# Look-ahead distance of the residual stage in a hand-synchronised five-engine graph-layer pipeline

A Trainium2 kernel in raw Bass, reviewed for correctness before it was run.

## The reference

~~~python
import numpy as np
import jax
import jax.numpy as jnp
def _softmax(x, axis=-1):
    return jax.nn.softmax(x, axis=axis)
def _gelu(x):
    return jax.nn.gelu(x, approximate=True)
def _silu(x):
    return jax.nn.silu(x)
def _sigmoid(x):
    return jax.nn.sigmoid(x)
def _layernorm(x, axis=-1, eps=1e-5):
    m = jnp.mean(x, axis=axis, keepdims=True)
    v = jnp.var(x, axis=axis, keepdims=True)
    return (x - m) / jnp.sqrt(v + eps)
def _scatter_add(tgt, idx, src, axis=0):
    return tgt.at[idx].add(src)
def _segment_sum(src, seg, n):
    return jax.ops.segment_sum(src, seg, n)
kernel_name = 'mk_adj_preln_d2_adj_512_28f7ba'
def setup_inputs(seed: int = 0):
    np.random.seed(seed)
    _w = jnp.asarray
    def _rec_inputs():
        import jax
        import jax.numpy as jnp
        _gk = jax.random.key(seed)
        x = -0.001547 + 1.001 * jax.random.normal(jax.random.fold_in(_gk, 1), (128, 128, 512), jnp.float32)
        _w = (1.0 + jnp.arange(128, dtype=jnp.float32)) ** -0.5
        _w = _w / _w.mean()
        _pij = jnp.clip(0.125 * _w[:, None] * _w[None, :], 0.0, 1.0)
        _a = jax.random.uniform(jax.random.fold_in(_gk, 2), (128, 128)) < _pij
        _a = jnp.logical_or(_a, jnp.swapaxes(_a, -1, -2))
        _a = jnp.logical_or(_a, jnp.eye(128, dtype=bool))
        _af = _a.astype(jnp.float32)
        _af = _af * jax.random.uniform(jax.random.fold_in(_gk, 3), (128, 128), jnp.float32, 0.05, 0.237401)
        adj = _af
        return x, adj
    x, adj = _rec_inputs()
    def _L0_gnn_setup():
        import jax, jax.numpy as jnp
        import numpy as np
        key = jax.random.key(seed)
        k1, k2, k3, k4 = jax.random.split(key, 4)
        B, D, N = (4, 128, 512)
        scale = 1.0 / np.sqrt(2 * D)
        x = jax.random.normal(k1, (B, D, N), dtype=jnp.float32)
        W1 = jax.random.normal(k2, (D, D), dtype=jnp.float32) * scale
        W2 = jax.random.normal(k3, (D, D), dtype=jnp.float32) * scale
        b = jax.random.normal(k4, (D,), dtype=jnp.float32) * scale
        return {'x': x, 'W1': W1, 'W2': W2, 'b': b}
    _L0_gnn_all = _L0_gnn_setup()
    _L0_gnn_in = {k: v for k, v in _L0_gnn_all.items() if k in ('b', )}
    del _L0_gnn_all
    def _L1_gnn_setup():
        import jax, jax.numpy as jnp
        import numpy as np
        B, N, D = (4, 2048, 512)
        H, HD = (8, 64)
        key = jax.random.key(seed)
        ks = jax.random.split(key, 6)
        x = jax.random.normal(ks[0], (B, N, D), dtype=jnp.float32)
        adj = (jax.random.uniform(ks[1], (N, N)) < 0.1).astype(jnp.float32)
        adj = jnp.maximum(adj, jnp.eye(N, dtype=jnp.float32))
        s = 0.02
        Wq = jax.random.normal(ks[2], (D, H * HD), dtype=jnp.float32) * s
        Wk = jax.random.normal(ks[3], (D, H * HD), dtype=jnp.float32) * s
        Wv = jax.random.normal(ks[4], (D, H * HD), dtype=jnp.float32) * s
        bq = jnp.zeros((H * HD,), dtype=jnp.float32)
        bk = jnp.zeros((H * HD,), dtype=jnp.float32)
        bv = jnp.zeros((H * HD,), dtype=jnp.float32)
        return {'x': x, 'adj': adj, 'Wq': Wq, 'bq': bq, 'Wk': Wk, 'bk': bk, 'Wv': Wv, 'bv': bv}
    _L1_gnn_all = _L1_gnn_setup()
    _L1_gnn_in = {k: v for k, v in _L1_gnn_all.items() if k in ('Wq', 'bq', 'Wk', 'bk', 'Wv', 'bv', )}
    del _L1_gnn_all
    return {
        "x": x,
        "adj": adj,
        "L0_gnn_b": _L0_gnn_in["b"],
        "L1_gnn_Wq": _L1_gnn_in["Wq"],
        "L1_gnn_bq": _L1_gnn_in["bq"],
        "L1_gnn_Wk": _L1_gnn_in["Wk"],
        "L1_gnn_bk": _L1_gnn_in["bk"],
        "L1_gnn_Wv": _L1_gnn_in["Wv"],
        "L1_gnn_bv": _L1_gnn_in["bv"],
    }
def reference(x, adj, L0_gnn_b, L1_gnn_Wq, L1_gnn_bq, L1_gnn_Wk, L1_gnn_bk, L1_gnn_Wv, L1_gnn_bv):
    import jax
    import jax.numpy as jnp
    def _L0_gnn_ref(x, W1, W2, b):
        import jax, jax.numpy as jnp
        import numpy as np
        A = jnp.einsum('od,bdn->bon', W1, x)
        C = jnp.einsum('od,bdn->bon', W2, x) + b[None, :, None]
        pre = A[:, :, None, :] + (C - A)[:, :, :, None]
        out = jnp.max(jax.nn.relu(pre), axis=-1)
        return out
    def _L1_gnn_ref(x, adj, Wq, bq, Wk, bk, Wv, bv):
        import jax, jax.numpy as jnp
        import numpy as np
        B, N, D = (4, 2048, 512)
        H, HD = (8, 64)
        b, n, _ = x.shape
        q = (x @ Wq + bq).reshape(b, n, H, HD)
        k = (x @ Wk + bk).reshape(b, n, H, HD)
        v = (x @ Wv + bv).reshape(b, n, H, HD)
        scores = jnp.einsum('bihd,bjhd->bhij', q, k) / jnp.sqrt(jnp.float32(HD))
        mask = jnp.where(adj == 0, jnp.float32(-1000000000.0), jnp.float32(0.0))
        scores = scores + mask[None, None, :, :]
        weights = jax.nn.softmax(scores, axis=-1)
        out = jnp.einsum('bhij,bjhd->bihd', weights, v)
        return out.reshape(b, n, H * HD)
    h = jnp.maximum(_layernorm(x, axis=-1), 0.0)
    x = x + _L0_gnn_ref(h, adj, adj, L0_gnn_b)
    h = jnp.maximum(_layernorm(x, axis=-1), 0.0)
    x = x + _L1_gnn_ref(h, adj, L1_gnn_Wq, L1_gnn_bq, L1_gnn_Wk, L1_gnn_bk, L1_gnn_Wv, L1_gnn_bv)
    return x
_drawn_inputs = setup_inputs
def setup_inputs(seed=0):
    import zlib
    import numpy as np
    out = dict(_drawn_inputs(seed))
    spreads = {'L1_gnn_bq': (0.0, 0.8), 'L1_gnn_bk': (0.0, 0.8), 'L1_gnn_bv': (0.0, 0.302)}
    factors = {'L0_gnn_b': 3.242, 'L1_gnn_Wq': 8.0, 'L1_gnn_Wk': 8.0}
    for name, (base, spread) in spreads.items():
        noise = np.random.default_rng([zlib.crc32(name.encode()), seed]).standard_normal(out[name].shape)
        drawn = base * np.exp(spread * noise) if base else spread * noise
        out[name] = jnp.asarray(drawn.astype(out[name].dtype))
    for name, factor in factors.items():
        out[name] = (out[name] * factor).astype(out[name].dtype)
    return out
~~~

## The kernel before

This version deadlocked:

~~~text
DeadlockException: Deadlock detected!
simulate(): machine quiescent with 24 timeline(s) still parked — deadlock:
  core 0 I-1314: parked on SemWait { wait: SyncWait { sync_type: semaphore, id: 126, ant_name: Some("norm_done"), wait_mode: sem_ge_imm, wait_value: Some(13), wait_reg: None }, receive_overhead_ns: 4 }
  core 0 I-2012: parked on SemWait { wait: SyncWait { sync_type: semaphore, id: 130, ant_name: Some("t_ready"), wait_mode: sem_ge_imm, wait_value: Some(12), wait_reg: None }, receive_overhead_ns: 7 }
  core 0 I-2014: parked on DeviceAcquire { device: Engine { engine: DVE, component: WAIT_STAGE }, role: OTHER, parts: DeviceParts { mask: 65535, mode: 0 } }
  core 0 I-2016: parked on DeviceAcquire { device: Engine { engine: DVE, component: WAIT_STAGE }, role: OTHER, parts: DeviceParts { mask: 65535, mode: 0 } }
  core 0 I-2018: parked on DeviceAcquire { device: Engine { engine: DVE, component: WAIT_STAGE }, role: OTHER, parts: DeviceParts { mask: 65535, mode: 0 } }
  core 0 I-3144: parked on DeviceAcquire { device: Engine { engine: PE, component: WAIT_STAGE }, role: OTHER, parts: DeviceParts { mask: 65535, mode: 0 } }
  core 0 I-3144: parked on SemWait { wait: SyncWait { sync_type: semaphore, id: 129, ant_name: Some("h_rest_done"), wait_mode: sem_ge_imm, wait_value: Some(12), wait_reg: None }, receive_overhead_ns: 29 }
  core 0 I-3145: parked on DeviceAcquire { device: Engine { engine: PE, component: WAIT_STAGE }, role: OTHER, parts: DeviceParts { mask: 65535, mode: 0 } }
[cut]
~~~

~~~python
from contextlib import ExitStack
import numpy as np
import concourse.bass as bass
from concourse import mybir
ALU = mybir.AluOpType
ACT = mybir.ActivationFunctionType
F32 = mybir.dt.float32
F16 = mybir.dt.float16
U32 = mybir.dt.uint32
AX = mybir.AxisListType
P = 128
H, HD = 8, 64
GROUP = 4
RING = 8
H_SCALE = 2.0 ** 11
W_SCALE = 2.0 ** 14
P_SCALE = 2.0 ** -21
BIAS_SHARE = 2.0 ** -8
EXP_BITS = 0x7F800000
LOAD_AHEAD, MOMENTS_AHEAD, NORM_AHEAD, PREP_AHEAD, X1_AHEAD = 8, 6, 5, 4, 2
ATTN_BEHIND, OUT_BEHIND = 5, 6
def graph_layers(nc, x, adj, b0, wq, bq, wk, bk, wv, bv, out):
    B, N, D = x.shape
    assert N == P and D == H * HD and B % (2 * GROUP) == 0
    KC = D // P
    VW = HD + 1
    VP = HD + 2
    with ExitStack() as ctx:
        def sb(name, shape, dt=F32):
            return ctx.enter_context(nc.sbuf_tensor(name, shape, dt))
        def ps(name, shape, dt=F32):
            return ctx.enter_context(nc.psum_tensor(name, shape, dt))
        def sem(name):
            return ctx.enter_context(nc.semaphore(name))
        ident = sb("ident", [P, P])
        ident16 = sb("ident16", [P, P], F16)
        ones = sb("ones", [P, P])
        adj_sb = sb("adj_sb", [P, P])
        mask8 = sb("mask8", [P, P])
        adjT = sb("adjT", [P, 2, P], F16)
        w_raw = sb("w_raw", [P, 3, KC, D])
        w16 = sb("w16", [P, 3, 2, KC, D], F16)
        bqk = sb("bqk", [P, 2, KC])
        b0_col = sb("b0_col", [P, 1])
        bv_rows = sb("bv_rows", [P, D])
        peak = sb("peak", [P, 4])
        peak_all = sb("peak_all", [P, 4])
        peak_min = sb("peak_min", [P, 4])
        pow2 = sb("pow2", [P, 4])
        pow2_inv = sb("pow2_inv", [P, 4])
        pow2_inv15 = sb("pow2_inv15", [P, 4])
        pow2_invx = sb("pow2_invx", [P, 4])
        up = sb("up", [P, 4])
        down = sb("down", [P, 4])
        undo = sb("undo", [P, 3])
        redo = sb("redo", [P, 2])
        score_scale = sb("score_scale", [P, 1])
        bqk_peak = sb("bqk_peak", [P, 2])
        w_peak = sb("w_peak", [P, 2])
        bqk_up = sb("bqk_up", [P, 2, KC])
        minus_half = sb("minus_half", [P, 1])
        eps = sb("eps", [P, 1])
        plus_minus = sb("plus_minus", [P, 2])
        x_in = sb("x_in", [P, RING, D])
        xbv = sb("xbv", [P, D])
        x1 = sb("x1", [P, RING, D])
        y = sb("y", [P, 2, D])
        stats = sb("stats", [P, 2, 6])
        mean_var = sb("mean_var", [P, 2, 2])
        var_eps = sb("var_eps", [P, 2, 1])
        inv_std = sb("inv_std", [P, 2, 1])
        h_mul = sb("h_mul", [P, 2, 2])
        h_add = sb("h_add", [P, 2, 1])
        h32 = sb("h32", [P, 2, D])
        h16 = sb("h16", [P, 4, 2, D], F16)
        hT = sb("hT", [P, 2, 2, KC, GROUP, P], F16)
        a_max = sb("a_max", [P, RING, 1])
        c_col = sb("c_col", [P, RING, 1])
        qk32 = sb("qk32", [P, 2, GROUP * P])
        qkT = sb("qkT", [P, 2, 2, 2, KC, GROUP, P], F16)
        v16 = sb("v16", [P, 2, 2, GROUP, H, VP], F16)
        masked = sb("masked", [P, H, P])
        row_max = sb("row_max", [P, H])
        shifted = sb("shifted", [P, H, P])
        probs = sb("probs", [P, H, P])
        probsT = sb("probsT", [P, 2, H, P], F16)
        inv_sum = sb("inv_sum", [P, 2, H // 2])
        out_scale = sb("out_scale", [P, 2, H // 2])
        attn = sb("attn", [P, 2, D])
        ring = ps("ring", [P, 4, 512])
        sc = ps("sc", [P, 2, 512])
        o_ps = ps("o_ps", [P, 2, 512])
        o_view = o_ps[:, :, 0:H // 2 * VW].rearrange("p t (h e) -> p t h e", e=VW)
        x_loaded = [sem(f"x_loaded{i}") for i in range(RING)]
        y_stored = [sem(f"y_stored{i}") for i in range(2)]
        adj_loaded, w_loaded, bias_loaded = sem("adj_loaded"), sem("w_loaded"), sem("bias_loaded")
        ident_step, pool_const = sem("ident_step"), sem("pool_const")
        peak_done, peak_all_done, scale_step, scale_done = sem("peak_done"), sem("peak_all_done"), sem("scale_step"), sem("scale_done")
        mask_done, adjT_ready, heads_done, rests_done = sem("mask_done"), sem("adjT_ready"), sem("heads_done"), sem("rests_done")
        bn_done, mv_done, norm_step, norm_done = sem("bn_done"), sem("mv_done"), sem("norm_step"), sem("norm_done")
        h32_done, h_head_done, h_rest_done = sem("h32_done"), sem("h_head_done"), sem("h_rest_done")
        t_ready, t_evac = sem("t_ready"), sem("t_evac")
        a_ready, a_evac = sem("a_ready"), sem("a_evac")
        qk_ready, qk_evac, qk_head_done, qk_rest_done = sem("qk_ready"), sem("qk_evac"), sem("qk_head_done"), sem("qk_rest_done")
        v_ready, v_head_done, v_evac = sem("v_ready"), sem("v_head_done"), sem("v_evac")
        s_ready, masked_done, max_done, shifted_done, probs_done = (
            sem("s_ready"), sem("masked_done"), sem("max_done"), sem("shifted_done"), sem("probs_done"))
        pt_ready, pt_head_done, pt_evac = sem("pt_ready"), sem("pt_head_done"), sem("pt_evac")
        o_ready, inv_sum_done, out_scale_done, o_evac = sem("o_ready"), sem("inv_sum_done"), sem("out_scale_done"), sem("o_evac")
        c_done, xc_done, x1_done, y_done = sem("c_done"), sem("xc_done"), sem("x1_done"), sem("y_done")
        def wait(eng, s, count):
            if not isinstance(count, int) or count > 0:
                eng.wait_ge(s, count)
        def in_range(base, k):
            return not isinstance(base, int) or 0 <= base + k < B
        def ring_place(k, i):
            return (5 * k + i) % 4
        def qk_place(k, u, part):
            return qkT[:, k // GROUP % 2, part, u // KC, u % KC, :, :].rearrange("p g n -> p (g n)")
        TAIL = [(B, k) for k in range(-ATTN_BEHIND, 0)]
        pairs_of_banks = (sc, ring)
        def slots(eng, slot):
            for k in range(RING):
                slot(0, k)
            with eng.Fori(RING, B - 2 * RING + 1, RING) as base:
                for k in range(RING):
                    slot(base, k)
            for k in range(RING):
                slot(B - RING, k)
        block = ctx.enter_context(nc.Block())
        @block.sync
        def _(sp):
            def load(base, k):
                if in_range(base, k):
                    wait(sp, x1_done, base + k - RING + 1)
                    sp.dma_start(x_in[:, k % RING, :], x[base + k, :, :]).then_inc(x_loaded[k % RING], 16)
            def store(base, k):
                if in_range(base, k):
                    sp.wait_ge(y_done, base + k + 1)
                    sp.dma_start(out[base + k, :, :], y[:, k % 2, :]).then_inc(y_stored[k % 2], 16)
            load(0, 0)
            sp.dma_start(adj_sb[:, :], adj).then_inc(adj_loaded, 16)
            load(0, 1)
            for j, w in enumerate((wq, wk, wv)):
                sp.dma_start(w_raw[:, j, :, :], w.rearrange("(c p) n -> p c n", p=P)).then_inc(w_loaded, 16)
            sp.dma_start(b0_col[:, :], b0.rearrange("(p a) -> p a", a=1)).then_inc(bias_loaded, 16)
            sp.dma_start(bqk[:, 0, :], bq.rearrange("(c p) -> p c", p=P), allow_slow_non_contiguous=True).then_inc(bias_loaded, 16)
            sp.dma_start(bqk[:, 1, :], bk.rearrange("(c p) -> p c", p=P), allow_slow_non_contiguous=True).then_inc(bias_loaded, 16)
            sp.dma_start(bv_rows[:, :], bv.partition_broadcast(P)).then_inc(bias_loaded, 16)
            for k in range(2, LOAD_AHEAD):
                load(0, k)
            def slot(base, k):
                store(base, k - OUT_BEHIND)
                load(base, k + LOAD_AHEAD)
            slots(sp, slot)
            for k in range(-OUT_BEHIND, 0):
                store(B, k)
            for k in range(2):
                sp.wait_ge(y_stored[k], 16 * (B // 2))
        @block.gpsimd
        def _(pool):
            pool.memset(ident[:, :], 0.0).then_inc(ident_step, 1)
            pool.memset(minus_half[:, :], -0.5).then_inc(pool_const, 1)
            pool.memset(eps[:, :], 1e-5).then_inc(pool_const, 1)
            pool.memset(plus_minus[:, 0:1], H_SCALE).then_inc(pool_const, 1)
            pool.memset(plus_minus[:, 1:2], -H_SCALE).then_inc(pool_const, 1)
            pool.wait_ge(ident_step, 1)
            pool.affine_select(out=ident[:, :], in_=ident[:, :], compare_op=ALU.not_equal, fill=1.0, base=0,
                               pattern=[[-1, P]], channel_multiplier=1).then_inc(ident_step, 1)
            pool.wait_ge(ident_step, 2)
            pool.tensor_copy(ident16[:, :], ident[:, :]).then_inc(pool_const, 1)
            pool.wait_ge(pool_const, 4)
            def norm_scales(base, k):
                if in_range(base, k):
                    r = k % 2
                    m = base + k
                    pool.wait_ge(mv_done, m + 1)
                    pool.tensor_tensor(var_eps[:, r, :], mean_var[:, r, 1:2], eps[:, :], ALU.add).then_inc(norm_step, 1)
                    pool.wait_ge(norm_step, 3 * m + 1)
                    pool.tensor_tensor(inv_std[:, r, :], var_eps[:, r, :], minus_half[:, :],
                                       ALU.pow).then_inc(norm_step, 1)
                    pool.wait_ge(norm_step, 3 * m + 2)
                    wait(pool, h_head_done, m - 1)
                    wait(pool, h32_done, m - 1)
                    pool.tensor_tensor(h_mul[:, r, :], inv_std[:, r, :].to_broadcast([P, 2]), plus_minus[:, :],
                                       ALU.mult).then_inc(norm_step, 1)
                    pool.wait_ge(norm_step, 3 * m + 3)
                    pool.tensor_tensor(h_add[:, r, :], mean_var[:, r, 0:1], h_mul[:, r, 1:2],
                                       ALU.mult).then_inc(norm_done, 1)
            def rest(base, k):
                if in_range(base, k):
                    pool.wait_ge(h32_done, base + k + 1)
                    pool.wait_ge(h_head_done, base + k + 1)
                    wait(pool, a_ready, base + k - 3)
                    pool.tensor_tensor(h16[:, k % 4, 1, :], h32[:, k % 2, :], h16[:, k % 4, 0, :],
                                       ALU.subtract).then_inc(h_rest_done, 1)
            def finish(base, k):
                if in_range(base, k):
                    m = base + k
                    pool.wait_ge(o_evac, m + 1)
                    pool.wait_ge(x1_done, m + 1)
                    wait(pool, y_stored[k % 2], (m - k % 2) * 8)
                    pool.tensor_tensor(y[:, k % 2, :], attn[:, k % 2, :], x1[:, k % RING, :],
                                       ALU.add).then_inc(y_done, 1)
            def add_c(base, k):
                if in_range(base, k):
                    m = base + k
                    wait(pool, y_done, m - RING + 1)
                    wait(pool, x1_done, m)
                    pool.tensor_tensor(xbv[:, :], x_in[:, k % RING, :], bv_rows[:, :], ALU.add).then_inc(xc_done, 1)
                    pool.wait_ge(xc_done, m + 1)
                    pool.wait_ge(c_done, m + 1)
                    pool.tensor_tensor(x1[:, k % RING, :], xbv[:, :],
                                       c_col[:, k % RING, :].to_broadcast([P, D]), ALU.add).then_inc(x1_done, 1)
            def qk_rest(base, k, u):
                if in_range(base, k):
                    count = 2 * (base + k) + u % 2 + 1
                    pool.wait_ge(qk_evac, count)
                    pool.wait_ge(qk_head_done, count)
                    pool.tensor_tensor(qk_place(k, u, 1), qk32[:, u % 2, :], qk_place(k, u, 0),
                                       ALU.subtract).then_inc(qk_rest_done, 1)
            norm_scales(0, 0)
            pool.wait_ge(peak_done, 6)
            pool.partition_all_reduce(peak_all[:, :], peak[:, :], P, bass.bass_isa.ReduceOp.max).then_inc(peak_all_done, 1)
            for k in range(MOMENTS_AHEAD):
                if k:
                    norm_scales(0, k)
                if k < NORM_AHEAD:
                    rest(0, k)
            pool.wait_ge(bias_loaded, 64)
            for k in range(X1_AHEAD):
                add_c(0, k)
            def slot(base, k):
                u = 2 * (k % GROUP)
                add_c(base, k + X1_AHEAD)
                rest(base, k + NORM_AHEAD)
                qk_rest(base, k, u)
                finish(base, k - OUT_BEHIND)
                norm_scales(base, k + MOMENTS_AHEAD)
                qk_rest(base, k, u + 1)
            slots(pool, slot)
            for k in range(-OUT_BEHIND, 0):
                finish(B, k)
        @block.scalar
        def _(act):
            def normalise(base, k):
                if in_range(base, k):
                    m = base + k
                    act.wait_ge(norm_done, m + 1)
                    wait(act, h_rest_done, m - 1)
                    wait(act, a_ready, m - 3)
                    args = dict(scale=h_mul[:, k % 2, 0:1], bias=h_add[:, k % 2, :])
                    nc.scalar.activation(h32[:, k % 2, :], x_in[:, k % RING, :], ACT.Relu, **args).then_inc(h32_done, 1)
                    nc.scalar.activation(h16[:, k % 4, 0, :], x_in[:, k % RING, :], ACT.Relu, **args).then_inc(h_head_done, 1)
            def qk_out(base, k, u):
                if in_range(base, k):
                    count = 2 * (base + k) + u % 2 + 1
                    act.wait_ge(qk_ready, count)
                    place = ring[:, ring_place(k, 1 + u % 2), :]
                    bias = bqk_up[:, u // KC, u % KC:u % KC + 1]
                    nc.scalar.activation(qk_place(k, u, 0), place, ACT.Identity, scale=P_SCALE, bias=bias).then_inc(qk_head_done, 1)
                    wait(act, qk_rest_done, count - 2)
                    nc.scalar.activation(qk32[:, u % 2, :], place, ACT.Identity, scale=P_SCALE, bias=bias).then_inc(qk_evac, 1)
            def v_head(base, k):
                if in_range(base, k):
                    act.wait_ge(v_ready, base + k + 1)
                    nc.scalar.activation(v16[:, 0, k // GROUP % 2, k % GROUP, :, 0:HD],
                                         ring[:, ring_place(k, 4), :].rearrange("p (h d) -> p h d", d=HD),
                                         ACT.Copy, scale=P_SCALE).then_inc(v_head_done, 1)
            def exps(base, k):
                if in_range(base, k):
                    m = base + k
                    act.wait_ge(shifted_done, m + 1)
                    wait(act, pt_ready, m)
                    nc.scalar.activation(probs[:, :, :], shifted[:, :, :], ACT.Exp, scale=HD ** -0.5).then_inc(probs_done, 1)
            def probs_head(base, k, banks=sc):
                if in_range(base, k):
                    m = base + k
                    act.wait_ge(pt_ready, m + 1)
                    wait(act, o_ready, m)
                    nc.scalar.activation(probsT[:, 0, :, :].rearrange("p h n -> p (h n)"),
                                         banks[:, 0:2, :].rearrange("p t n -> p (t n)"), ACT.Copy).then_inc(pt_head_done, 1)
            def c_of(base, k):
                if in_range(base, k):
                    m = base + k
                    act.wait_ge(a_evac, m + 1)
                    wait(act, x1_done, m - RING + 1)
                    nc.scalar.activation(c_col[:, k % RING, :], a_max[:, k % RING, :], ACT.Relu, scale=down[:, 3:4],
                                         bias=b0_col[:, :]).then_inc(c_done, 1)
            normalise(0, 0)
            act.wait_ge(scale_done, 2)
            act.wait_ge(adjT_ready, 1)
            nc.scalar.activation(adjT[:, 0, :], ring[:, 0, 0:P], ACT.Identity, scale=up[:, 3:4]).then_inc(heads_done, 1)
            for j in range(3):
                nc.scalar.activation(w16[:, j, 0, :, :], w_raw[:, j, :, :], ACT.Identity, scale=up[:, j:j + 1]).then_inc(heads_done, 1)
            for k in range(1, NORM_AHEAD):
                normalise(0, k)
            act.wait_ge(bias_loaded, 64)
            act.wait_ge(scale_done, 6)
            for k in range(X1_AHEAD):
                c_of(0, k)
            def slot(base, k):
                u = 2 * (k % GROUP)
                v_head(base, k - 1)
                c_of(base, k + X1_AHEAD)
                normalise(base, k + NORM_AHEAD)
                qk_out(base, k, u)
                exps(base, k - ATTN_BEHIND)
                qk_out(base, k, u + 1)
                probs_head(base, k - ATTN_BEHIND)
            slots(act, slot)
            v_head(B, -1)
            exps(*TAIL[0])
            for i, graph in enumerate(TAIL):
                probs_head(*graph, pairs_of_banks[i % 2])
                if i + 1 < len(TAIL):
                    exps(*TAIL[i + 1])
        @block.vector
        def _(dve):
            def stats_of(base, k):
                if in_range(base, k):
                    m = base + k
                    dve.wait_ge(x_loaded[k % RING], 16 * 1 + (m - k % RING) * 2)
                    nc.vector.bn_stats(stats[:, k % 2, :], x_in[:, k % RING, :]).then_inc(bn_done, 1)
            def moments_wait(base, k):
                if in_range(base, k):
                    dve.wait_ge(bn_done, base + k + 1)
                    wait(dve, norm_done, base + k - 1)
            def moments_of(base, k):
                if in_range(base, k):
                    nc.vector.bn_aggr(mean_var[:, k % 2, :], stats[:, k % 2, :]).then_inc(mv_done, 1)
            def transpose_out(base, k, place):
                if in_range(base, k):
                    m = base + k
                    dve.wait_ge(t_ready, m + 1)
                    nc.vector.tensor_copy(
                        hT[:, k // GROUP % 2, :, :, k % GROUP, :].rearrange("p s c n -> p (s c) n"),
                        ring[:, place, :].bitcast(F16).rearrange("p (s n) -> p s n", n=P)).then_inc(t_evac, 1)
            def adjacency_out(base, k, place):
                if in_range(base, k):
                    m = base + k
                    dve.wait_ge(a_ready, m + 1)
                    wait(dve, c_done, m - RING + 1)
                    nc.vector.tensor_reduce(a_max[:, k % RING, :], ring[:, place, :], AX.X, ALU.max).then_inc(a_evac, 1)
            def v_rest(base, k):
                if in_range(base, k):
                    dve.wait_ge(v_head_done, base + k + 1)
                    nc.vector.scalar_tensor_tensor(
                        v16[:, 1, k // GROUP % 2, k % GROUP, :, 0:HD],
                        ring[:, ring_place(k, 4), :].rearrange("p (h d) -> p h d", d=HD), P_SCALE,
                        v16[:, 0, k // GROUP % 2, k % GROUP, :, 0:HD], ALU.mult, ALU.subtract).then_inc(v_evac, 1)
            def probs_rest(base, k, banks=sc):
                if in_range(base, k):
                    dve.wait_ge(pt_head_done, base + k + 1)
                    nc.vector.tensor_tensor(probsT[:, 1, :, :].rearrange("p h n -> p (h n)"),
                                            banks[:, 0:2, :].rearrange("p t n -> p (t n)"),
                                            probsT[:, 0, :, :].rearrange("p h n -> p (h n)"), ALU.subtract).then_inc(pt_evac, 1)
            def softmax_shift(base, k, banks=sc):
                if in_range(base, k):
                    m = base + k
                    dve.wait_ge(s_ready, m + 1)
                    nc.vector.scalar_tensor_tensor(masked[:, :, :], banks[:, 0:2, :].rearrange("p t (h n) -> p (t h) n", n=P),
                                                   score_scale[:, :], mask8[:, :].unsqueeze(1).to_broadcast([P, H, P]),
                                                   ALU.mult, ALU.add).then_inc(masked_done, 1)
                    dve.wait_ge(masked_done, m + 1)
                    nc.vector.tensor_reduce(row_max[:, :], masked[:, :, :], AX.X, ALU.max).then_inc(max_done, 1)
                    dve.wait_ge(max_done, m + 1)
                    wait(dve, probs_done, m)
                    nc.vector.tensor_tensor(shifted[:, :, :], masked[:, :, :],
                                            row_max[:, :].unsqueeze(2).to_broadcast([P, H, P]), ALU.subtract).then_inc(shifted_done, 1)
            def attention_out(base, k):
                if in_range(base, k):
                    m = base + k
                    dve.wait_ge(o_ready, m + 1)
                    nc.vector.reciprocal(inv_sum[:, :, :], o_view[:, :, :, HD]).then_inc(inv_sum_done, 1)
                    dve.wait_ge(inv_sum_done, m + 1)
                    nc.vector.tensor_scalar(out_scale[:, :, :], inv_sum[:, :, :], undo[:, 2:3], None,
                                            ALU.mult).then_inc(out_scale_done, 1)
                    dve.wait_ge(out_scale_done, m + 1)
                    wait(dve, y_done, m - 1)
                    nc.vector.tensor_tensor(attn[:, k % 2, :].rearrange("p (t h d) -> p t h d", t=2, d=HD),
                                            o_view[:, :, :, 0:HD],
                                            out_scale[:, :, :].unsqueeze(3).to_broadcast([P, 2, H // 2, HD]),
                                            ALU.mult).then_inc(o_evac, 1)
            stats_of(0, 0)
            moments_wait(0, 0)
            moments_of(0, 0)
            dve.wait_ge(adj_loaded, 16)
            nc.vector.tensor_reduce(peak[:, 3:4], adj_sb[:, :], AX.X, ALU.max, apply_absolute_value=True).then_inc(peak_done, 1)
            nc.vector.tensor_scalar(mask8[:, :], adj_sb[:, :], 0.0, -8e9, ALU.is_equal, ALU.mult).then_inc(mask_done, 1)
            nc.vector.memset(v16[:, 0, :, :, :, HD:VW].rearrange("p a g h e -> p (a g h) e"), 1.0).then_inc(mask_done, 1)
            dve.wait_ge(w_loaded, 48)
            for j in range(3):
                nc.vector.tensor_reduce(w_peak[:, j:j + 1] if j < 2 else peak[:, 2:3],
                                        w_raw[:, j, :, :].rearrange("p c n -> p (c n)"), AX.X, ALU.max,
                                        apply_absolute_value=True).then_inc(peak_done, 1)
            dve.wait_ge(bias_loaded, 64)
            nc.vector.tensor_reduce(bqk_peak[:, :], bqk[:, :, :], AX.X, ALU.max, apply_absolute_value=True).then_inc(peak_done, 1)
            dve.wait_ge(peak_done, 5)
            nc.vector.scalar_tensor_tensor(peak[:, 0:2], bqk_peak[:, :], BIAS_SHARE, w_peak[:, :], ALU.mult, ALU.max).then_inc(peak_done, 1)
            dve.wait_ge(peak_all_done, 1)
            nc.vector.tensor_scalar(peak_min[:, :], peak_all[:, :], 2.0 ** -40, None, ALU.max).then_inc(scale_step, 1)
            dve.wait_ge(scale_step, 1)
            nc.vector.tensor_scalar(pow2[:, :].bitcast(U32), peak_min[:, :].bitcast(U32), EXP_BITS, None,
                                    ALU.bitwise_and).then_inc(scale_step, 1)
            dve.wait_ge(scale_step, 2)
            nc.vector.reciprocal(pow2_inv[:, :], pow2[:, :]).then_inc(scale_step, 1)
            dve.wait_ge(scale_step, 3)
            nc.vector.tensor_scalar(pow2_inv15[:, :], pow2_inv[:, :], 1.5, None, ALU.mult).then_inc(scale_step, 1)
            dve.wait_ge(scale_step, 4)
            nc.vector.tensor_scalar(pow2_invx[:, :].bitcast(U32), pow2_inv15[:, :].bitcast(U32), EXP_BITS, None,
                                    ALU.bitwise_and).then_inc(scale_step, 1)
            dve.wait_ge(scale_step, 5)
            nc.vector.tensor_scalar(up[:, :], pow2_invx[:, :], W_SCALE, None, ALU.mult).then_inc(scale_done, 1)
            nc.vector.tensor_scalar(down[:, :], pow2[:, :], 1.0 / (W_SCALE * H_SCALE), None, ALU.mult).then_inc(scale_done, 1)
            dve.wait_ge(scale_done, 2)
            nc.vector.tensor_scalar(undo[:, :], down[:, 0:3], 1.0 / P_SCALE, None, ALU.mult).then_inc(scale_done, 1)
            nc.vector.tensor_scalar(redo[:, :], up[:, 0:2], H_SCALE * P_SCALE, None, ALU.mult).then_inc(scale_done, 1)
            dve.wait_ge(scale_done, 4)
            nc.vector.tensor_tensor(score_scale[:, :], undo[:, 0:1], undo[:, 1:2], ALU.mult).then_inc(scale_done, 1)
            nc.vector.tensor_tensor(bqk_up[:, :, :], bqk[:, :, :], redo[:, :].unsqueeze(2).to_broadcast([P, 2, KC]),
                                    ALU.mult).then_inc(scale_done, 1)
            dve.wait_ge(heads_done, 1)
            nc.vector.scalar_tensor_tensor(adjT[:, 1, :], ring[:, 0, 0:P], up[:, 3:4], adjT[:, 0, :],
                                           ALU.mult, ALU.subtract).then_inc(rests_done, 1)
            for k in range(1, GROUP):
                stats_of(0, k)
                moments_wait(0, k)
                moments_of(0, k)
            for j in range(3):
                dve.wait_ge(heads_done, j + 2)
                nc.vector.scalar_tensor_tensor(w16[:, j, 1, :, :].rearrange("p c n -> p (c n)"),
                                               w_raw[:, j, :, :].rearrange("p c n -> p (c n)"), up[:, j:j + 1],
                                               w16[:, j, 0, :, :].rearrange("p c n -> p (c n)"),
                                               ALU.mult, ALU.subtract).then_inc(rests_done, 1)
            for k in range(GROUP, MOMENTS_AHEAD):
                stats_of(0, k)
                moments_wait(0, k)
                moments_of(0, k)
            for k in range(PREP_AHEAD):
                transpose_out(0, k, 2 * k % 4)
                adjacency_out(0, k, (2 * k + 1) % 4)
            dve.wait_ge(mask_done, 2)
            dve.wait_ge(scale_done, 6)
            def slot(base, k):
                transpose_out(base, k + PREP_AHEAD, ring_place(k, 0))
                softmax_shift(base, k - ATTN_BEHIND)
                v_rest(base, k - 1)
                attention_out(base, k - OUT_BEHIND)
                stats_of(base, k + MOMENTS_AHEAD)
                moments_wait(base, k + MOMENTS_AHEAD)
                adjacency_out(base, k + PREP_AHEAD, ring_place(k, 3))
                moments_of(base, k + MOMENTS_AHEAD)
                probs_rest(base, k - ATTN_BEHIND)
            slots(dve, slot)
            v_rest(B, -1)
            attention_out(B, -OUT_BEHIND)
            softmax_shift(*TAIL[0], pairs_of_banks[0])
            for i, graph in enumerate(TAIL):
                if i + 1 < len(TAIL):
                    softmax_shift(*TAIL[i + 1], pairs_of_banks[(i + 1) % 2])
                probs_rest(*graph, pairs_of_banks[i % 2])
                attention_out(*graph)
        @block.tensor
        def _(pe):
            PAIRS = ((0, 0), (0, 1), (1, 0))
            def transposes(base, k, place):
                if in_range(base, k):
                    pe.wait_ge(h_rest_done, base + k + 1)
                    t = ring[:, place, :].bitcast(F16)
                    for s in range(2):
                        for c in range(KC):
                            i = s * KC + c
                            last = nc.tensor.transpose(t[:, i * P:(i + 1) * P], h16[:, k % 4, s, c * P:(c + 1) * P], ident16[:, :])
                    last.then_inc(t_ready, 1)
            def adjacency(base, k, place):
                if in_range(base, k):
                    for i, (s, t) in enumerate(PAIRS):
                        last = nc.tensor.matmul(ring[:, place, :], adjT[:, s, :], h16[:, k % 4, t, :],
                                                start=(i == 0), stop=(i == 2))
                    last.then_inc(a_ready, 1)
            def qk_chunk(base, k, u, place):
                if in_range(base, k):
                    j, col = u // KC, u % KC
                    for c in range(KC):
                        for i, (s, t) in enumerate(PAIRS):
                            last = nc.tensor.matmul(ring[:, place, :], w16[:, j, s, c, col * P:(col + 1) * P],
                                                    hT[:, k // GROUP % 2, t, c, :, :].rearrange("p g n -> p (g n)"),
                                                    start=(c == 0 and i == 0), stop=(c == KC - 1 and i == 2))
                    last.then_inc(qk_ready, 1)
            def v_rows(base, k, place):
                if in_range(base, k):
                    for c in range(KC):
                        for i, (s, t) in enumerate(PAIRS):
                            last = nc.tensor.matmul(ring[:, place, :], hT[:, k // GROUP % 2, s, c, k % GROUP, :],
                                                    w16[:, 2, t, c, :], start=(c == 0 and i == 0),
                                                    stop=(c == KC - 1 and i == 2))
                    last.then_inc(v_ready, 1)
            def scores(base, k, banks=sc, in_tail=False):
                if in_range(base, k):
                    m = base + k
                    pe.wait_ge(qk_rest_done, 2 * (m - k % GROUP + GROUP))
                    if not in_tail:
                        wait(pe, pt_evac, m)
                    for c in range(KC):
                        for i, (s, t) in enumerate(PAIRS):
                            for half in range(2):
                                rows = slice(half * HD, half * HD + HD)
                                last = nc.tensor.matmul(banks[:, half, c * P:(c + 1) * P],
                                                        qkT[rows, k // GROUP % 2, s, 0, c, k % GROUP, :],
                                                        qkT[rows, k // GROUP % 2, t, 1, c, k % GROUP, :],
                                                        start=(i == 0), stop=(i == 2))
                    last.then_inc(s_ready, 1)
            def probs_transposed(base, k, banks=sc):
                if in_range(base, k):
                    pe.wait_ge(probs_done, base + k + 1)
                    for i in range(H):
                        last = nc.tensor.transpose(banks[:, i // 4, i % 4 * P:(i % 4 + 1) * P], probs[:, i, :], ident[:, :])
                    last.then_inc(pt_ready, 1)
            def probs_times_v(base, k):
                if in_range(base, k):
                    m = base + k
                    pe.wait_ge(pt_evac, m + 1)
                    pe.wait_ge(v_evac, m + 1)
                    wait(pe, o_evac, m)
                    for h in range(H):
                        for i, (s, t) in enumerate(PAIRS):
                            w = HD if t else VW
                            last = nc.tensor.matmul(o_view[:, h // 4, h % 4, 0:w], probsT[:, s, h % 2 * 4 + h // 2, :],
                                                    v16[:, t, k // GROUP % 2, k % GROUP, h, 0:w],
                                                    start=(i == 0), stop=(i == 2))
                    last.then_inc(o_ready, 1)
            pe.wait_ge(ident_step, 2)
            pe.wait_ge(adj_loaded, 16)
            nc.tensor.transpose(ring[:, 0, 0:P], adj_sb[:, :], ident[:, :]).then_inc(adjT_ready, 1)
            pe.wait_ge(rests_done, 1)
            pe.wait_ge(pool_const, 5)
            for k in range(PREP_AHEAD):
                if k >= 2:
                    pe.wait_ge(t_evac, k - 1)
                    pe.wait_ge(a_evac, k - 1)
                transposes(0, k, 2 * k % 4)
                adjacency(0, k, (2 * k + 1) % 4)
            pe.wait_ge(rests_done, 4)
            def slot(base, k):
                n = base + k
                u = 2 * (k % GROUP)
                if isinstance(base, int) and n == 0:
                    pe.wait_ge(t_evac, PREP_AHEAD)
                    pe.wait_ge(a_evac, PREP_AHEAD)
                if in_range(base, k + PREP_AHEAD):
                    wait(pe, qk_evac, 2 * n - 1)
                transposes(base, k + PREP_AHEAD, ring_place(k, 0))
                scores(base, k - ATTN_BEHIND)
                if in_range(base, k):
                    if k % GROUP == 0:
                        pe.wait_ge(t_evac, n + GROUP)
                    wait(pe, qk_evac, 2 * n)
                qk_chunk(base, k, u, ring_place(k, 1))
                if in_range(base, k):
                    pe.wait_ge(a_evac, n + PREP_AHEAD if not isinstance(base, int) else min(n + PREP_AHEAD, B))
                qk_chunk(base, k, u + 1, ring_place(k, 2))
                probs_transposed(base, k - ATTN_BEHIND)
                if in_range(base, k + PREP_AHEAD):
                    wait(pe, v_evac, n)
                adjacency(base, k + PREP_AHEAD, ring_place(k, 3))
                if in_range(base, k):
                    wait(pe, t_evac, n + PREP_AHEAD + 1 if not isinstance(base, int) else min(n + PREP_AHEAD + 1, B))
                    wait(pe, qk_evac, 2 * n - 1)
                v_rows(base, k, ring_place(k, 4))
                probs_times_v(base, k - ATTN_BEHIND)
            slots(pe, slot)
            scores(*TAIL[0])
            pe.wait_ge(v_evac, B)
            pe.wait_ge(qk_evac, 2 * B)
            pe.wait_ge(t_evac, B)
            pe.wait_ge(a_evac, B)
            for i, (base, k) in enumerate(TAIL):
                if i + 1 < len(TAIL):
                    if i:
                        pe.wait_ge(pt_evac, base + k)
                    scores(*TAIL[i + 1], pairs_of_banks[(i + 1) % 2], in_tail=True)
                probs_transposed(base, k, pairs_of_banks[i % 2])
                probs_times_v(base, k)
_INS = ["x", "adj", "L0_gnn_b", "L1_gnn_Wq", "L1_gnn_bq", "L1_gnn_Wk", "L1_gnn_bk", "L1_gnn_Wv", "L1_gnn_bv"]
def kernel(**inputs):
    import concourse.bacc as _bacc
    from concourse.bass_utils import run_bass_kernel_spmd as _run
    nc = _bacc.Bacc("TRN2", target_bir_lowering=False, num_devices=1)
    arrays, args = {}, []
    for name in _INS:
        a = np.ascontiguousarray(inputs[name])
        arrays[f"in_{name}"] = a
        args.append(nc.dram_tensor(f"in_{name}", a.shape, mybir.dt.from_np(a.dtype), kind="ExternalInput").ap())
    out = nc.dram_tensor("out_x", inputs["x"].shape, F32, kind="ExternalOutput").ap()
    graph_layers(nc, *args, out)
    r = _run(nc, [arrays], core_ids=[0])
    return r.results[0]["out_x"]
~~~

## The change

The kernel runs 128 graphs through layer norm, an adjacency max layer and masked attention, as a software pipeline over five engines ordered by counting semaphores. Each graph passes its stages at fixed distances from the current slot. The change sets the distance at which `c_of` and `add_c` build the residual `x1` to one slot ahead. That fits the eight-deep `x1` ring to the point where `finish` consumes an entry, six slots behind.

~~~diff
--- before.py
+++ after.py
@@ -16,9 +16,9 @@
 W_SCALE = 2.0 ** 14
 P_SCALE = 2.0 ** -21
 BIAS_SHARE = 2.0 ** -8
 EXP_BITS = 0x7F800000
-LOAD_AHEAD, MOMENTS_AHEAD, NORM_AHEAD, PREP_AHEAD, X1_AHEAD = 8, 6, 5, 4, 2
+LOAD_AHEAD, MOMENTS_AHEAD, NORM_AHEAD, PREP_AHEAD, X1_AHEAD = 8, 6, 5, 4, 1
 ATTN_BEHIND, OUT_BEHIND = 5, 6
 def graph_layers(nc, x, adj, b0, wq, bq, wk, bk, wv, bv, out):
     B, N, D = x.shape
     assert N == P and D == H * HD and B % (2 * GROUP) == 0
~~~

## The check

The check is the build for the chip, then a run in the instruction-level simulator with its race detector on. The run must end, and the outputs must be finite and agree with the reference within bounds. The ways it can end:

A. it passes
B. a data race: two accesses to the same memory (SBUF, PSUM or DRAM) that nothing orders, a PSUM bank conflict among them
C. a semaphore race: a wait that different increments can meet, or an increment or clear that is not ordered with a wait and can change what the wait sees
D. deadlock or hang: instructions wait on each other for ever, whether the build finds the cycle, the simulator stops, or the run times out
E. NaN or inf turns up in an output or on the way
F. wrong values: finite, but they differ from the reference by more than the check allows
G. a read of memory that was never written or still holds another tile's data, or an access out of bounds
H. the build refuses the kernel: no space, an operand or instruction that the hardware rules do not allow, or a check of the builder such as low-precision accumulation
I. the chip stops the program with an error

## The review, before the run

**The old deadlock.** The dump shows `h_rest_done` stuck at 11 and `norm_done` at 12, so Pool stopped in slot 6 before `rest(11)`. With distance 2, slot 6 opens with `add_c(8)`, whose `wait(pool, y_done, m - RING + 1)` needs `y_done >= 1`. That increment comes from `finish(0)`, later in the same Pool slot, so Pool waits on itself. With distance 1, `add_c(8)` runs in slot 7 and `finish(0)` in slot 6. In general `add_c(n+1)` needs `y_done >= n-6`, which `finish(n-7)` gave in slot n-1.

**Other users of the distance.**
- `c_of(n+1)` needs `a_evac >= n+2`, given in DVE slot n-3, and `x1_done >= n-6`. `add_c(n+1)` needs `c_done` from the same ACT slot, which needs nothing from Pool slot n.
- `load(n+8)` needs `x1_done >= n+1`, now given in Pool slot n-1. DVE reads that load in slot n+2.
- The prologue makes graph 0 only and slot 0 makes graph 1. Slot 126 makes graph 127, and slot 127 is out of range. `x1_done` reaches 128.

**Cycles inside one slot.** PE takes only `shifted`→`probs_done`, `v_evac`, `t_evac`, `pt_evac` and `o_evac` from its own slot, and each rests on an earlier PE step. ACT, DVE and PE take Pool results only from earlier slots. No cycle remains.

**Ring banks.** Use 5n+i goes to bank (5n+i)%4, and each use waits for the use four before: `qk_evac 2n-1`, `qk_evac 2n`, `a_evac n+4`, `v_evac n`, `t_evac n+5`. This holds through slot 124.

**Least trusted place.** From slot 124 `adjacency` has dropped out, so `qk_chunk(125, u+1)` reuses the bank of `v_rows(123)` with no direct `v_evac` wait. `scores(120)` has already waited for `pt_evac >= 120`, from `probs_rest(119)` in DVE slot 124, after `v_rest(123)` in that slot. `qk_evac >= 250` covers `v_head(123)`. It is ordered, by engine order.

**Tail.** `scores(124)` goes to ring banks 0 and 1 after all four evacuation counts are full. Later pairs wait for `pt_evac`, and ACT, DVE and PE agree on `pairs_of_banks[i % 2]`. `masked` is rewritten there with only DVE program order behind the earlier read. This is a write after a read on an in-order engine.

**Buffers.**
- `x_in`: reload waits on `x1_done`, which follows `c_done`, `a_evac`, `h_rest_done` and both normalise outputs.
- `x1` is guarded by `y_done`, `xbv` by `x1_done`, `c_col` by `x1_done`, and `a_max` by `c_done`.
- `h16` waits `a_ready >= m-3`; `h32` waits `h_rest_done >= m-1`; `h_mul` waits both normalise counts.
- `hT`, `qkT` and `v16`: reuse follows a PE increment issued after the last reader.
- `attn` waits `y_done`, and `y` waits `y_stored` at 8·(m − m%2), with one store in flight per semaphore.
- `x_loaded`: the wait of 16 + 2·(m − m%8) equals 16·(m//8+1).

**PSUM rules.** The Trainium skill page "PSUM — Partial Sum Buffer" says a starting matmul clears accumulation bits over its whole bank in the quadrants it writes. Groups here are sequential per bank, and the two row halves of `scores` use different banks. ACT and DVE reads of one bank are chained by `heads_done`, `v_head_done` and `pt_head_done`.

**Loop bounds.** `Fori(8, 113, 8)` covers bases 8 to 112. The largest index inside it is 119+8 = 127.

**Numerics.** The adjacency layer adds one constant per row, so the second layer norm equals the first and reuse of `h` is valid. `bv` can be added outside because weights sum to one. The head order `h % 2 * 4 + h // 2` matches the score layout. Every row has a nonzero diagonal in `adj`. The fp16 head and rest pairs stay in range, and the pad column of `v16` is never read.

Operands and allocations are unchanged from a version that already built and ran.

Chances: A 86%, B 5%, C 1%, D 3%, E 1%, F 2%, G 1%, H 0.5%, I 0.5%.
Forecast: A

## The result

The version failed with a data race.

~~~text
RaceCondition: Single-core race (core 0)
WRITE(masked) without proper synchronization with prior op READ(masked) which is DVE instruction #1527, but this WRITE is only synchronized with DVE instructions through #1526.
Prior Instruction I-2510 : DVE TensorTensor wait:S[probs_done]>=123 out=[dt.float32@shifted_set:[[1024, 128], [1, 1024]]] in=[dt.float32@masked_set:[[1024, 128], [1, 1024]], dt.float32@row_max_set:[[8, 128], [1, 8], [0, 128]]] op=AluOpType.subtract  update:S[shifted_done]++1
Current Instruction I-2512 : DVE TensorScalarPtr wait:S[s_ready]>=125 out=[dt.float32@masked_set:[[1024, 128], [1, 1024]]] in=[dt.float32@ring_set:[[2048, 128], [1, 1024]], dt.float32@score_scale_set:[[1, 128], [1, 1]], dt.float32@mask8_set:[[128, 128], [0, 8], [1, 128]]] op0=AluOpType.mult reverse0=False op1=AluOpType.add reverse1=False apply_transpose=False is_tensor_scalar_addr=False is_scalar_tensor_tensor=True is_tensor_tensor_scan=False negate_second_output=False  update:S[masked_done]++1
~~~

## The repair

A later version passed the same check. Against the failing version:

~~~diff
--- before.py
+++ after.py
@@ -358,6 +358,7 @@
             def softmax_shift(base, k, banks=sc):
                 if in_range(base, k):
                     m = base + k
+                    wait(dve, shifted_done, m)
                     dve.wait_ge(s_ready, m + 1)
                     nc.vector.scalar_tensor_tensor(masked[:, :, :], banks[:, 0:2, :].rearrange("p t (h n) -> p (t h) n", n=P),
                                                    score_scale[:, :], mask8[:, :].unsqueeze(1).to_broadcast([P, H, P]),
~~~

## Why

**The two instructions.** The prior instruction is a TensorTensor subtract that waits `probs_done >= 123`. The code has one such wait on DVE, `wait(dve, probs_done, m)` in `softmax_shift`, so it belongs to graph 123. It reads `masked`. The current instruction waits `s_ready >= 125`. That is `dve.wait_ge(s_ready, m + 1)` with m = 124, so it is graph 124's write of `masked`.

**Where they stand.** With B = 128, `TAIL` holds graphs 123 to 127. DVE runs `softmax_shift(*TAIL[0], pairs_of_banks[0])`. The first trip of the tail loop then begins at once with `softmax_shift(*TAIL[i + 1], ...)`. Apart from the wait for `s_ready`, nothing stands on DVE between graph 123's subtract and graph 124's write. `masked` has one buffer, `[P, H, P]`.

**What orders them.** Inside graph 123's call, DVE waits `max_done >= 124`, which proves that the reduce before the subtract has finished. This fits the message's "synchronized with DVE instructions through #1526", one short of the subtract at #1527. The subtract increments only `shifted_done`, and DVE never waits on that semaphore. ACT does, in `exps`.

The remaining route is `s_ready >= 125`, from PE's `scores(124)`.
- Before it, PE waits for `pt_evac >= 123` and for the full counts of `v_evac`, `qk_evac`, `t_evac` and `a_evac`.
- The DVE increments behind these all come from instructions earlier than graph 123's subtract.
- On the first tail trip, `if i:` skips the loop's own `pt_evac` wait, whose count would be the same 123.

PE therefore carries no news of the subtract, and only program order is left. The checker does not accept that.

**Why only here.** In `slot`, `probs_rest` of the same graph follows `softmax_shift` and waits `pt_head_done >= m+1`. That count rests on `pt_ready`, then `probs_done`, then `shifted_done >= m+1`, so the next write of `masked` is covered. The tail moves the next shift ahead of this graph's `probs_rest` in order to overlap them, and so loses the chain. On later tail trips, `attention_out` of the previous graph waits `out_scale_done`. That is incremented by a DVE instruction later than the last subtract, and the message counts coverage as a prefix ("through #1526"). By that reading graphs 125 to 127 were covered. The run stopped at its first report, so it does not show this directly.

**The change under review.** `X1_AHEAD` has no part in the fault. The version before it deadlocked, with `norm_done` awaited at 13 and `t_ready` at 12, long before the tail. Lowering the distance let the run reach graph 124, where a gap already in the code came to light.

**The repair.** The one added line is `wait(dve, shifted_done, m)`, ahead of the write. For m = 124 it needs 124 increments, which are the subtracts of graphs 0 to 123. It is a true order on completion of the reader, so it cures the gap instead of hiding it. It adds no cycle: the increment comes from an earlier instruction of the same queue, and nothing that instruction needs stands behind the new wait. For graph 0 the helper emits no wait. In the main loop the wait repeats what `probs_rest` already ensures. The later version passed with this line alone, so nothing else needed changing for this check.

A wait placed only ahead of `softmax_shift` for `TAIL[1]` should also be enough (not run).

## On a chip

Not settled by what is shown. The Trainium skill page "VectorE: DVE Perf Modes" says the flush after a Vector instruction is no data-visibility fence and reports stale data when a read follows a write on the same engine without a semaphore. The hazard here is a write after a read, for which it gives no measurement, so possible harm to graph 123's `shifted` is unproven.

## The review in hindsight

The review found the exact place and let it go: "`masked` is rewritten there with only DVE program order behind the earlier read. This is a write after a read on an in-order engine." It assumed, without checking, that queue order on one engine counts as an order for the race detector.

The kernel itself argues against that. In `add_c`, Pool both reads and rewrites `xbv`, and it still guards the rewrite with `wait(pool, x1_done, m)`. The review listed that very guard ("`xbv` by `x1_done`"). `softmax_shift` also waits on DVE's own `masked_done` and `max_done` between neighbouring instructions. Asking which DVE wait names `shifted_done` would have found none. Comparing `slot` with the tail would then have shown that the tail puts the covering `probs_rest` after the next shift.

The review was right that the old deadlock was cured and that the tail's bank waits hold. It spent its "least trusted place" on the `v_rows(123)` bank and gave B only 5%. Its closing comfort, "a version that already built and ran", covers operands and allocations only: that version stopped before the tail.

## What to carry to other kernels

When a change cures a deadlock, review the code after the old stopping point as new, because the deadlocked run did not reach it. In a drained tail that reorders the loop body, list each single-buffered tile again and find the semaphore that orders its last reader before the next writer, even when both sit on one engine. The checker counted a same-engine read as finished only up to the last instruction a wait covered; program order alone was not enough.
